# A change to a kernel

A Trainium2 kernel in raw Bass. Each change is traced through the code before it is run; then its result is given, and at the end why.

## The inputs

From the reference program:

~~~python
kernel_name = 'mk_hybrid_d1_jaxref_r8_d9f480'
~~~

The reference program's inputs, by name, type and shape:

~~~text
L0_attn_a_x: float32 [1, 2048, 128]
L0_attn_a_W_Q: float32 [128, 128]
L0_attn_a_W_K: float32 [128, 128]
L0_attn_a_W_V: float32 [128, 128]
L0_attn_a_W_O: float32 [128, 128]
L0_attn_b_w_qkv: float32 [384, 128]
L0_attn_b_w_out: float32 [128, 128]
L0_ffn_W_r: float32 [128, 128]
L0_ffn_W_k: float32 [128, 128]
L0_ffn_W_v: float32 [128, 128]
L0_ffn_mu_r: float32 [128]
L0_ffn_mu_k: float32 [128]
~~~

## The kernel

This version passes the check below. Parts that the changes do not touch are left out, as marked.

~~~python
from contextlib import ExitStack
from collections import namedtuple
from itertools import zip_longest
from math import factorial, floor
import numpy as np
import concourse.bass as bass
from concourse import mybir
F32 = mybir.dt.float32
BF16 = mybir.dt.bfloat16
F32R = mybir.dt.float32r
I32 = mybir.dt.int32
ALU = mybir.AluOpType
ACT = mybir.ActivationFunctionType
AX = mybir.AxisListType
P = 128
T = 2048
D = 128
H = 16
HD = D // H
TILES = T // P
CH = 512
NCH = T // CH
TPC = CH // P
G = H // 4
PAIRS = H // 2
EPS = 1e-5
HALVES = 2
PRODUCTS = HALVES * HALVES
POS_ROWS = 4
CONST_ROWS = POS_ROWS + HALVES
STRIDE, PROD_ROW, SHIFT_ROW = 8, 4, 56
SIDE = 64
BOUND = 30.0
SHIFT = -32.0
UNDERFLOW = 104.0
FAR_GROUPS = 2
LOG2_E, LN2_HIGH, LN2_LOW = 1.4426950408889634, 0.693359375, -2.12194440054690583e-4
TO_INTEGER = 1.5 * 2.0 ** 23
LEAST = -87.0
V1 = HD + 1
WARM_UP = 1
KEEP = 4
W_Q, W_K, W_V, W_O, W_R, W_KK, W_VV, W_QKV, W_OUT, MU_R, MU_K = (
    0, 128, 256, 384, 512, 640, 768, 896, 1280, 1408, 1409)
N_W = 1410
W_FIRST = W_O
C_ID, C_SAME, C_TRI, C_BLK, C_HM, C_CQ, C_SQ, C_CK, C_SK = 0, 128, 256, 384, 512, 528, 656, 784, 912
N_C = 1040
C_FIRST = C_BLK
B_ID, B_TRI = 0, 128
N_B = 256
def program(nc, x_in, w_in, c_in, cb_in, krow_in, qrow_in, out):
    with ExitStack() as ctx:
        def sb(name, shape, dt):
            return ctx.enter_context(nc.sbuf_tensor(name, shape, dt))
        def sem(name):
            return ctx.enter_context(nc.semaphore(name))
        ps = ctx.enter_context(nc.psum_tensor("ps", [P, 8, CH], F32))
# ... lines 59 to 81 left out
        negmax = sb("negmax", [P, H * TILES], F32)
        omu = sb("omu", [P, 2], F32)
        rden = sb("rden", [P, TILES * H], F32)
        parts_last = sb("parts_last", [P, 2, HALVES, CH], F32)
        with ExitStack() as rows:
            def row_tensor(name):
                return rows.enter_context(nc.sbuf_tensor(name, [P, PAIRS, CH], F32R))
            qr = [row_tensor(f"qr{n}") for n in range(NCH)]
            kr = [row_tensor(f"kr{n}") for n in range(NCH - 1)]
            with nc.sbuf_tensor("parts_mid", [P, 2, 2, HALVES, CH], F32) as parts_mid:
# ... lines 92 to 95 left out
        scr = sb("scr", [P, 16 * T], F32)
        xt_a = probs[:, 0:T]
        xh_a = probs[:, T:2 * T]
        area = [scr[:, T * i:T * (i + 1)] for i in range(13)]
        (att_t, xh, prev_r, prev_k, mix_rt, mix_k, relu_k, kact, gate_r, spare, xt_b, q_tmp, qft) = area
        k_rot, k_exp, k_relu, k_feat = gate_r, spare, relu_k, kact
        q_rot, q_exp, q_relu, q_feat = prev_r, prev_k, mix_rt, mix_k
        heads_out = mix_k
        k_tmp = att_t
        xt_f = scr[:, 13 * T:14 * T + 1]
        vb = scr[:, 14 * T + 8:14 * T + 8 + TILES * (D + 1)].rearrange("p (t n) -> p t n", t=TILES)
        kvb = scr[:, 15 * T + CH:15 * T + CH + D + H]
        w_mu = scr[:, 15 * T + 2 * CH:15 * T + 2 * CH + 2 * D].rearrange("p (i n) -> p i n", i=2)
        nmt = probs[:, 0:2 * P].rearrange("p (a q) -> p a q", a=2)
        far_x, far_n, far_p, far_probs = (probs[:, 2 * CH * i:2 * CH * (i + 1)].rearrange("p (h q) -> p h q", h=2) for i in range(1, 5))
        far_ot = probs[:, 10 * CH:11 * CH]
        nmp = probs[:, 2 * P:6 * P].rearrange("p (a i q) -> p a i q", a=2, i=HALVES)
        kc = nc.dram_tensor("kc", [NCH, 2, PAIRS, CONST_ROWS, CH], F32, kind="Internal").ap()
        qc = nc.dram_tensor("qc", [NCH, 2, PAIRS, CONST_ROWS, CH], F32, kind="Internal").ap()
        ms = nc.dram_tensor("ms", [2, P, HALVES, P], F32, kind="Internal").ap()
        def sems(names):
            return [sem(s) for s in names.split()]
        x_loaded = [sem(f"x_loaded{n}") for n in range(NCH)]
        x_again = [sem(f"x_again{n}") for n in range(NCH)]
        rows_loaded = [[[sem(f"{m}_rows_loaded{n}_{side}") for side in range(2)] for m in "qk"] for n in range(NCH)]
# ... lines 121 to 123 left out
        w_loaded, w_rest, c_loaded, c_rest, cb_loaded, stored = sems("w_loaded w_rest c_loaded c_rest cb_loaded stored")
        ln1_ready = [sem(f"ln1_ready{n}") for n in range(NCH)]
        pool_ready, dve_step = sems("pool_ready dve_step")
        ln_var, ln_rstd, ln_shift, xh_ready, xt_psum, xt_ready = (
            [sem(f"{s}{i}") for i in range(4)] for s in ("ln_var", "ln_rstd", "ln_shift", "xh_ready", "xt_psum", "xt_ready"))
# ... lines 129 to 135 left out
        s_done, exp_done, mask_done, pv_done, ot_ready, o_recip, o_norm = sems(
            "s_done exp_done mask_done pv_done ot_ready o_recip o_norm")
        att_ready, y_psum, y_added = sems("att_ready y_psum y_added")
        mu_ready, shifted, mixed, fk_psum, fr_psum, relu_ready, gate_ready, kact_ready, fv_psum, f_added = sems(
            "mu_ready shifted mixed fk_psum fr_psum relu_ready gate_ready kact_ready fv_psum f_added")
# ... lines 141 to 143 left out
        ident = cs[:, C_ID:C_ID + P]
        block = ctx.enter_context(nc.Block())
        def live(c, pair, kb):
            reach = floor((2 * BOUND + UNDERFLOW) * 2.0 ** (pair + 1)) + 1
            return max(0, P * kb - CH * c), min(CH, P * (kb + 1) - 1 + reach - CH * c)
        def pair_blocks(c, pair):
            diagonal = [(TPC * c + j, *live(c, pair, TPC * c + j)) for j in range(TPC)]
            diagonal[0] = (TPC * c, 0, CH)
            full = [(kb, *live(c, pair, kb)) for kb in range(TPC * c) if live(c, pair, kb)[1] > 0]
            if not full:
                return diagonal
            mixed_in = min(TPC - 1, len(full))
            order = [b for pair_of in zip(diagonal, full[:mixed_in]) for b in pair_of]
            return order + diagonal[mixed_in:] + full[mixed_in:]
        def far_blocks(c, pair):
            near = {kb: w1 for kb, _, w1 in pair_blocks(c, pair)}
            return [(kb, near.get(kb, 0)) for kb in range(TPC * (c + 1)) if near.get(kb, 0) < CH]
        Unit = namedtuple("Unit", "c g i lane n last blocks masked step masks")
        ORDER = ((1, 1), (1, 2), (1, 3), (0, 0), (0, 1), (0, 2), (0, 3), (1, 0), (2, 1), (2, 2), (2, 3), (2, 0), (3, 1), (3, 2), (3, 0), (3, 3))
        def units_of(group, lane):
            c, g = group
            both = list(zip_longest(*(pair_blocks(c, 2 * g + u) for u in range(2))))
            return [(c, g, i, lane, i == len(both) - 1, blocks) for i, blocks in enumerate(both)]
        plan = []
# ... lines 168 to 174 left out
        ends = [unit for unit in plan if unit.last]
        place = {(unit.c, unit.g): k for k, unit in enumerate(ends)}
        TURN, SCALE = 1, 2
        assert all(b.n - a.n >= SCALE for a, b in zip(ends, ends[1:]))
        STEPS = plan[-1].step + sum(b is not None for b in plan[-1].blocks)
        def step_of(unit, u):
            return unit.step + (u if unit.blocks[0] else 0)
        def steps_with(unit):
            return unit.step + sum(b is not None for b in unit.blocks)
        def probs_slot(unit):
            i = unit.n
            if i % 4 == 1:
                return x[:, :, :].rearrange("p t d -> p (t d)").rearrange("p (h q) -> p h q", h=4)
            k = (0, 0, 1, 2)[i % 4]
            return probs[:, k * 4 * CH:(k + 1) * 4 * CH].rearrange("p (h q) -> p h q", h=4)
        def at_least(eng, s, count):
            if count > 0:
                eng.wait_ge(s, count)
        def cols(n):
            return slice(CH * n, CH * (n + 1))
        def tiles(n):
            return slice(TPC * n, TPC * (n + 1))
        def ln_apply(engine, waits, l, n, dst):
            waits.wait_ge(ln_rstd[l], n + 1)
            for j in range(TPC):
                ins = engine.tensor_scalar(dst[:, P * j:P * (j + 1)], x[:, TPC * n + j, :], negmean[:, n, j:j + 1],
                                           rstd[:, n, j:j + 1], ALU.add, ALU.mult)
            ins.then_inc(xh_ready[l] if l != LN1 else ln1_ready[n], 1)
        def each(*stages):
            for stage in stages:
                for n in range(NCH):
                    stage(n)
        def in_turn(*stages):
            for n in range(NCH + len(stages) - 1):
                for i, stage in enumerate(stages):
                    if stage and 0 <= n - i < NCH:
                        stage(n - i)
        def but_first(stage):
            return lambda n: stage(n) if n else None
        def trail(first, second):
            for n in range(NCH + 1):
                if n < NCH:
                    first(n)
                if n:
                    second(n - 1)
        def low(n):
            return n
        def high(n):
            return 4 + n
        LN1, LN2, LN3, LN4 = range(4)
        ROW_LOADS = 16 * PRODUCTS
        CONST_LOADS = 16 * 2 * 2
        ZEROED = {(1, 1): 1, (0, 0): 2, (2, 1): 3, (2, 0): 4, (3, 0): 5, (3, 1): 6}
        @block.sync
        def _(sp):
            xd = x_in.rearrange("(t p) d -> p t d", p=P)
            def load_x(n):
                sp.dma_start(x[:, tiles(n), :], xd[:, tiles(n), :]).then_inc(x_loaded[n], 16)
            def wait_zeroed(n, m, sides):
                if (n, m) == (0, 1):
                    sp.wait_ge(first_zeroed, 1)
                elif (n, m) == (1, 0):
                    for side in sides:
                        sp.wait_ge(*((first_zeroed, 2), (half_zeroed, 1))[side])
                else:
                    sp.wait_ge(zeroed, ZEROED[n, m])
# ... lines 241 to 258 left out
            def copy_constants(i, a, b, m):
                dst, src = ((qc, qrow_in), (kc, krow_in))[m]
                sp.dma_start(dst[a:b].rearrange("n s j r t -> (n s j) (r t)"),
                             src[a:b].rearrange("n j t -> (n j) t")).then_inc(const_copied[i], 16)
            FIRST = ((0, 1), (1, 0), (1, 1))
# ... lines 264 to 288 left out
            for m in range(2):
                constant_rows(NCH - 1, m)
                for side in range(2):
                    product_rows(NCH - 1, m, side)
            sp.wait_ge(flag_ready, 1)
            small = sp.value_load(flag[0:1, 0:1], min_val=0, max_val=1)
            with sp.If(small == 0):
                for n in range(NCH):
                    sp.wait_ge(const_loaded[n][0], CONST_LOADS)
                sp.wait_ge(g_parts, 2)
                sp.dma_start(ms.rearrange("a p i q -> p a (i q)"), nmp.rearrange("p a i q -> p a (i q)")).then_inc(g_stored, 16)
                sp.wait_ge(g_stored, 16)
                for s in range(2):
                    a = SIDE * s + SHIFT_ROW
                    for n in range(NCH):
                        sp.dma_start(qr[n][a:a + HALVES, :, :].bitcast(F32).rearrange("i j (b q) -> i (j b) q", q=P),
                                     ms[s, 32 * n:32 * (n + 1)].rearrange("p i q -> i p q")).then_inc(g_rows, 16)
            sp.wait_ge(pv_done, 4 + 1 + max(unit.n for unit in plan if unit.n % 4 == 1))
            for n in range(NCH):
                sp.dma_start(x[:, tiles(n), :], xd[:, tiles(n), :]).then_inc(x_again[n], 16)
            od = out.rearrange("(t p) d -> p t d", p=P)
            for n in range(NCH):
                sp.wait_ge(f_added, NCH + n + 1)
                sp.dma_start(od[:, tiles(n), :], x[:, tiles(n), :]).then_inc(stored, 16)
            sp.wait_ge(stored, 16 * NCH)
        @block.gpsimd
        def _(pool):
            nc.gpsimd.memset(neghalf[:], -0.5).then_inc(pool_ready, 1)
            nc.gpsimd.memset(kr[1].bitcast(F32)[:, :, :], 0.0).then_inc(zeroed, 1)
            pool.wait_ge(pool_ready, 1)
            def rstd_of(l, n):
                pool.wait_ge(ln_var[l], n + 1)
                nc.gpsimd.tensor_tensor(rstd[:, n], veps[:, n], neghalf[:], ALU.pow).then_inc(ln_rstd[l], 1)
            def shift_of(l, n):
                rstd_of(l, n)
                pool.wait_ge(ln_rstd[l], n + 1)
                nc.gpsimd.tensor_tensor(shift_by[:, n], negmean[:, n], rstd[:, n], ALU.mult).then_inc(ln_shift[l], 1)
            def shift(f, n):
                pool.wait_ge(xt_ready[(LN2, LN4)[f]], n + 1)
                nc.gpsimd.tensor_scalar(prev_r[:, cols(n)], xt_f[:, cols(n)], omu[:, 0:1], 0.0, ALU.mult, ALU.add).then_inc(shifted, 1)
            def turned_qk(n):
                for s, (a, b) in enumerate(((q_rot, q_tmp), (k_rot, k_tmp))):
                    pool.wait_ge((rot_parts_q, rot_parts_k)[s], n + 1)
                    nc.gpsimd.tensor_tensor(a[:, cols(n)], a[:, cols(n)], b[:, cols(n)], ALU.add).then_inc(rot_ready, 1)
            for n in range(NCH):
                rstd_of(LN1, n)
# ... lines 335 to 340 left out
            for n in range(1, NCH - 1):
                for m in range(2):
                    for side in range(2):
                        pool.wait_ge(rows_loaded[n][m][side], ROW_LOADS)
            nc.gpsimd.memset(kr[3].bitcast(F32)[:, :, :], 0.0).then_inc(zeroed, 1)
            each(lambda n: shift_of(LN2, n), lambda n: shift(0, n))
            each(lambda n: shift_of(LN3, n))
            for n in range(NCH - 1):
                turned_qk(n)
            each(lambda n: shift_of(LN4, n), lambda n: shift(1, n))
        @block.scalar
        def _(act):
            act.wait_ge(pool_ready, 1)
            nc.scalar.activation(warm[:, 0:1], neghalf[:, 0:1], ACT.Exp).then_inc(exp_done, 3)
            for z, pairs in ((kr[0], PAIRS), (qr[1], PAIRS // 2)):
                nc.scalar.activation(z[:, 0:pairs, :].rearrange("p j t -> p (j t)"),
                                     neghalf[:, 0:1].broadcast_to([P, pairs * CH]), ACT.Copy, scale=0.0).then_inc(first_zeroed, 1)
            def turned(psum, ready, n, bank, dst):
                act.wait_ge(psum, n + 1)
                nc.scalar.copy(dst, ps[:, bank, :]).then_inc(ready, 1)
            def take_high(n, s):
                act.wait_ge(qk_psum, 2 * n + s + 1)
                nc.scalar.activation(parts[n][s][0].bitcast(F32R), ps[:, 4 + 2 * s + n % 2, :], ACT.Copy,
                                     scale=(float(HD) ** -0.5, 1.0)[s]).then_inc(hi_ready, 1)
            def take_xt(n):
                turned(xt_psum[LN1], xt_ready[LN1], n, 0, xt_a[:, cols(n)])
            def take_values(n):
                act.wait_ge(v_psum, n + 1)
                act.wait_ge(vaug_ready, 1)
                nc.scalar.copy(vaug[:, tiles(n), 0:H * V1].rearrange("p t (h v) -> p t h v", h=H)[:, :, :, 0:HD],
                               ps[:, 2 + n % 2, :].rearrange("p (t h v) -> p t h v", t=TPC, h=H)).then_inc(v_ready[n % 2], 1)
# ... lines 372 to 382 left out
            def exps(unit):
                slot = probs_slot(unit)
                act.wait_ge(pv_done, unit.n + 1)
                for u, block in enumerate(unit.blocks):
                    if block:
                        _, w0, w1 = block
                        n = step_of(unit, u)
                        act.wait_ge(s_done, n + 1)
                        b = 2 * (n % 3)
                        nc.scalar.activation(slot[:, 2 * u:2 * u + 2, w0:w1], ps[:, b:b + 2, w0:w1], ACT.Exp).then_inc(exp_done, 1)
            for unit in plan:
                exps(unit)
            def ln_act(l, n):
                act.wait_ge(ln_shift[l], n + 1)
                for j in range(TPC):
                    t = TPC * n + j
                    ins = nc.scalar.activation(xh[:, P * t:P * (t + 1)], x[:, t, :], ACT.Identity,
                                               bias=shift_by[:, n, j:j + 1], scale=rstd[:, n, j:j + 1])
                ins.then_inc(xh_ready[l], 1)
            def load_table(f):
                nc.scalar.activation(warm[:, 0:1], neghalf[:, 0:1], f)
            def relu(f, n):
                act.wait_ge(fk_psum, NCH * f + n + 1)
                nc.scalar.activation(relu_k[:, cols(n)], ps[:, high(n), :], ACT.Relu).then_inc(relu_ready, 1)
            def gate(f, n):
                act.wait_ge(fr_psum, NCH * f + n + 1)
                nc.scalar.activation(gate_r[:, cols(n)], ps[:, low(n), :], ACT.Sigmoid).then_inc(gate_ready, 1)
            def take_v(n):
                act.wait_ge(bv_psum, n + 1)
                nc.scalar.copy(vb[:, tiles(n), 0:D], ps[:, high(n), :].rearrange("p (t d) -> p t d", t=TPC)).then_inc(bv_ready, 1)
            def feature_parts(s, n):
                src, e, r = ((q_rot, q_exp, q_relu), (k_rot, k_exp, k_relu))[s]
                act.wait_ge(*((rot_ready, 2 * n + s + 1) if n < NCH - 1 else (rot_last, s + 1)))
                nc.scalar.activation(e[:, cols(n)], src[:, cols(n)], ACT.Exp).then_inc(feat_act, 1)
                nc.scalar.activation(r[:, cols(n)], src[:, cols(n)], ACT.Relu).then_inc(feat_act, 1)
            def turned_f(f, n):
                l = (LN2, LN4)[f]
                turned(xt_psum[l], xt_ready[l], n, low(n), xt_f[:, 1 + CH * n:1 + CH * (n + 1)])
            def last_gate(n):
                gate(0, n)
                if n == NCH - 1:
                    load_table(ACT.Exp)
            load_table(ACT.Sigmoid)
            ln_act(LN2, 0)
            turned_f(0, 0)
            in_turn(but_first(lambda n: ln_act(LN2, n)), but_first(lambda n: turned_f(0, n)), lambda n: relu(0, n), last_gate, None,
                    lambda n: ln_act(LN3, n),
                    lambda n: turned(xt_psum[LN3], xt_ready[LN3], n, low(n), xt_b[:, cols(n)]))
            trail(lambda n: [feature_parts(s, n) for s in range(2)], take_v)
            each(lambda n: turned(qft_psum, qft_ready, n, low(n), qft[:, cols(n)]),
                 lambda n: turned(nt_psum, nt_ready, n, low(n), att_t[:, cols(n)]))
# ... lines 434 to 436 left out
        def _(dve):
            steps = [0]
            def then(ins):
                steps[0] += 1
                ins.then_inc(dve_step, 1)
                dve.wait_ge(dve_step, steps[0])
            def ln_stats(l, n):
                for j in range(TPC):
                    steps[0] += 1
                    nc.vector.bn_stats(stats[:, n, j, :], x[:, TPC * n + j, :]).then_inc(dve_step, 1)
                for j in range(TPC):
                    dve.wait_ge(dve_step, steps[0] - TPC + 1 + j)
                    ins = nc.vector.bn_aggr(mv[:, n, j, :], stats[:, n, j, :])
                then(ins)
                nc.vector.tensor_scalar(negmean[:, n], mv[:, n, :, 0], -1.0, None, ALU.mult)
                nc.vector.tensor_scalar(veps[:, n], mv[:, n, :, 1], EPS, None, ALU.add).then_inc(ln_var[l], 1)
            def ln1_stats(n):
                dve.wait_ge(x_loaded[n], 16)
                ln_stats(LN1, n)
            def ln1_apply(n):
                if n % 2 == 0:
                    ln_apply(nc.vector, dve, LN1, n, xh_a[:, cols(n)])
            def low_half(n, s):
                dve.wait_ge(hi_ready, 2 * n + s + 1)
                nc.vector.scalar_tensor_tensor(parts[n][s][1], ps[:, 4 + 2 * s + n % 2, :], (float(HD) ** -0.5, 1.0)[s],
                                               parts[n][s][0], ALU.mult, ALU.subtract).then_inc(parts_ready, 1)
            def take_values(n):
                dve.wait_ge(v_psum, n + 1)
                nc.vector.tensor_copy(vaug[:, tiles(n), 0:H * V1].rearrange("p t (h v) -> p t h v", h=H)[:, :, :, 0:HD],
                                      ps[:, 2 + n % 2, :].rearrange("p (t h v) -> p t h v", t=TPC, h=H)).then_inc(v_ready[n % 2], 1)
# ... lines 467 to 522 left out
                def go(ins):
                    g_steps[0] += 1
                    ins.then_inc(g_step, 1)
                    dve.wait_ge(g_step, g_steps[0])
# ... lines 527 to 552 left out
            def turn_sums(k):
                dve.wait_ge(pv_done, 4 + ends[k].n + 1)
                at_least(dve, o_norm, k)
                nc.vector.transpose(ot[:], ps[:, 6 + ends[k].lane, :]).then_inc(ot_ready, 1)
            def scale(k):
                c, g = ends[k].c, ends[k].g
                for m in range(2):
                    if k == (place[0, 0], 0)[m]:
                        for side in range(2):
                            dve.wait_ge(rows_loaded[0][m][side], ROW_LOADS)
                dve.wait_ge(ot_ready, k + 1)
                sums = ot[:, :].rearrange("p (b r) -> p b r", r=32)
                if c > 0 and g < FAR_GROUPS:
                    then(nc.vector.tensor_tensor(summed[:], sums[:, :, 0:V1], far[:, FAR_GROUPS * (c - 1) + g], ALU.add))
                    sums = summed
                nc.vector.reciprocal(o_inv[:], sums[:, :, HD]).then_inc(o_recip, 1)
                dve.wait_ge(o_recip, k + 1)
                nc.vector.tensor_tensor(att[:, cols(c)].rearrange("p (b r) -> p b r", r=32)[:, :, HD * g:HD * (g + 1)], sums[:, :, 0:HD],
                                        o_inv[:].unsqueeze(2).broadcast_to([P, 4 * TPC, HD]), ALU.mult).then_inc(o_norm, 1)
                if k == max(place[c, i] for i in range(G)):
                    dve.wait_ge(o_norm, k + 1)
                    nc.vector.transpose(att_t[:, cols(c)], att[:, cols(c)]).then_inc(att_ready, 1)
            def follow(unit):
                if unit.masked:
                    w0 = unit.blocks[0][1]
                    slot = probs_slot(unit)[:, :, w0:w0 + P]
                    dve.wait_ge(exp_done, 3 + steps_with(unit))
                    nc.vector.tensor_tensor(slot, slot, cs[:, C_TRI:C_TRI + P].unsqueeze(1).broadcast_to([P, 4, P]),
                                            ALU.min).then_inc(mask_done, 1)
                for k, end in enumerate(ends):
                    if unit.n == end.n + TURN:
                        turn_sums(k)
                    if unit.n == end.n + SCALE:
                        scale(k)
            for unit in plan:
                follow(unit)
            turn_sums(len(ends) - 1)
            scale(len(ends) - 1)
            dve.wait_ge(c_rest, 16)
            dve.wait_ge(w_rest, 16)
            nc.vector.tensor_scalar(omu[:, :], w[:, MU_R:MU_K + 1], -1.0, 1.0, ALU.mult, ALU.add).then_inc(dve_step, 1)
            steps[0] += 1
            dve.wait_ge(dve_step, steps[0])
            nc.vector.memset(vb[:, :, D:D + 1], 1.0)
            nc.vector.memset(xt_f[:, 0:1], 0.0)
            nc.vector.tensor_scalar(w_mu[:, 0], w[:, W_KK:W_KK + D], w[:, MU_K:MU_K + 1], None, ALU.mult)
            nc.vector.tensor_scalar(w_mu[:, 1], w[:, W_KK:W_KK + D], omu[:, 1:2], None, ALU.mult).then_inc(mu_ready, 1)
            def add_y(n):
                dve.wait_ge(x_again[n], 16)
                dve.wait_ge(y_psum, n + 1)
                nc.vector.tensor_tensor(x[:, tiles(n), :], ps[:, high(n), :].rearrange("p (t d) -> p t d", t=TPC), x[:, tiles(n), :],
                                        ALU.add).then_inc(y_added, 1)
                dve.wait_ge(y_added, n + 1)
                ln_stats(LN2, n)
            def mix_r(f, n):
                dve.wait_ge(shifted, NCH * f + n + 1)
                nc.vector.scalar_tensor_tensor(mix_rt[:, cols(n)], xt_f[:, 1 + CH * n:1 + CH * (n + 1)], w[:, MU_R:MU_R + 1],
                                               prev_r[:, cols(n)], ALU.mult, ALU.add).then_inc(mixed, 1)
            def k_squared(f, n):
                dve.wait_ge(relu_ready, NCH * f + n + 1)
                nc.vector.scalar_tensor_tensor(kact[:, cols(n)], ps[:, high(n), :], 0.0, relu_k[:, cols(n)],
                                               ALU.max, ALU.mult).then_inc(kact_ready, 1)
            def add_mix(f, n, l):
                dve.wait_ge(gate_ready, NCH * f + n + 1)
                dve.wait_ge(fv_psum, NCH * f + n + 1)
                then(nc.vector.tensor_tensor(gate_r[:, cols(n)], ps[:, high(n), :], gate_r[:, cols(n)], ALU.mult))
                nc.vector.tensor_tensor(x[:, tiles(n), :], x[:, tiles(n), :], gate_r[:, cols(n)].rearrange("p (t d) -> p t d", t=TPC),
                                        ALU.add).then_inc(f_added, 1)
                if l is not None:
                    dve.wait_ge(f_added, NCH * f + n + 1)
                    ln_stats(l, n)
            def rope(s, n):
                rot, tmp_all, bank, c_cos, c_sin = ((q_rot, q_tmp, high(n), C_CQ, C_SQ), (k_rot, k_tmp, low(n), C_CK, C_SK))[s]
                dve.wait_ge((bq_psum, bk_psum)[s], n + 1)
                a = ps[:, bank, :].rearrange("p (t h e) -> p t h e", t=TPC, h=H)
                cos, sin = (cs[:, c0 + HD * TPC * n:c0 + HD * TPC * (n + 1)].rearrange("p (t e) -> p t e", t=TPC).unsqueeze(2)
                            for c0 in (c_cos, c_sin))
                r, tmp = (z[:, cols(n)].rearrange("p (t h e) -> p t h e", t=TPC, h=H) for z in (rot, tmp_all))
                e = HD // 2
                nc.vector.tensor_tensor(r, a, cos.broadcast_to([P, TPC, H, HD]), ALU.mult)
                nc.vector.tensor_tensor(tmp[:, :, :, 0:e], a[:, :, :, e:], sin[:, :, :, 0:e].broadcast_to([P, TPC, H, e]), ALU.mult)
                nc.vector.tensor_tensor(tmp[:, :, :, e:], a[:, :, :, 0:e], sin[:, :, :, e:].broadcast_to([P, TPC, H, e]),
                                        ALU.mult).then_inc((rot_parts_q, rot_parts_k)[s], 1)
                if n == NCH - 1:
                    dve.wait_ge((rot_parts_q, rot_parts_k)[s], NCH)
                    nc.vector.tensor_tensor(rot[:, cols(n)], rot[:, cols(n)], tmp_all[:, cols(n)], ALU.add).then_inc(rot_last, 1)
            def features(n):
                for s, (e, r, feat) in enumerate(((q_exp, q_relu, q_feat), (k_exp, k_relu, k_feat))):
                    dve.wait_ge(feat_act, 4 * n + 2 * s + 2)
                    nc.vector.scalar_tensor_tensor(feat[:, cols(n)], e[:, cols(n)], 1.0, r[:, cols(n)],
                                                   ALU.min, ALU.add).then_inc(feat_ready, 1)
            each(add_y)
            trail(lambda n: (mix_r(0, n), k_squared(0, n)), lambda n: add_mix(0, n, LN3))
            for n in range(NCH + 2):
                if n < NCH:
                    rope(0, n)
                    rope(1, n)
# ... lines 650 to 652 left out
            nc.vector.tensor_tensor(kvb[:, 0:D], ps[:, high(0), 0:D], cs[:, C_BLK:C_BLK + D], ALU.mult)
            nc.vector.tensor_scalar(kvb[:, D:D + H], cs[:, C_HM:C_HM + H], ps[:, high(0), D:D + 1], None, ALU.mult).then_inc(kv_ready, 1)
            def divide(n):
                dve.wait_ge(n_psum, n + 1)
# ... lines 657 to 663 left out
            def add_y2(n):
                dve.wait_ge(y2_psum, n + 1)
                nc.vector.tensor_tensor(x[:, tiles(n), :], ps[:, high(n), :].rearrange("p (t d) -> p t d", t=TPC), x[:, tiles(n), :],
                                        ALU.add).then_inc(y2_added, 1)
                dve.wait_ge(y2_added, n + 1)
                ln_stats(LN4, n)
# ... lines 670 to 673 left out
        def _(pe):
            def turn(src, bank, done):
                for j in range(TPC):
                    ins = nc.tensor.transpose(ps[:, bank, P * j:P * (j + 1)], src[:, P * j:P * (j + 1)], ident)
                ins.then_inc(done, 1)
            def natural(bank, src, c0):
                for j in range(TPC):
                    ins = nc.tensor.matmul(ps[:, bank, P * j:P * (j + 1)], src[:, P * j:P * (j + 1)], w[:, c0:c0 + D],
                                           start=True, stop=True)
                return ins
            def turn_ln1(n):
                pe.wait_ge(ln1_ready[n], 1)
                at_least(pe, xt_ready[LN1], n)
                turn(xh_a[:, cols(n)], 0, xt_psum[LN1])
            def query_or_key(n, s):
                pe.wait_ge(xt_ready[LN1], n + 1)
                if n >= 2:
                    pe.wait_ge(parts_ready, 2 * (n - 2) + s + 1)
                nc.tensor.matmul(ps[:, 4 + 2 * s + n % 2, :], w[:, (W_Q, W_K)[s]:(W_Q, W_K)[s] + D], xt_a[:, cols(n)],
                                 start=True, stop=True).then_inc(qk_psum, 1)
            def values(n):
                at_least(pe, v_ready[n % 2], n // 2)
                natural(2 + n % 2, xt_a[:, cols(n)], W_V).then_inc(v_psum, 1)
            def gram_products():
                for i, c0 in enumerate((W_Q, W_K)):
                    ins = nc.tensor.matmul(ps[:, 1, P * i:P * (i + 1)], w[:, c0:c0 + D], w[:, c0:c0 + D], start=True, stop=True)
                ins.then_inc(gram_psum, 1)
            def fourth_powers():
                pe.wait_ge(gram_ready, 1)
                for i in range(2):
                    ins = nc.tensor.matmul(ps[:, 1, P * i:P * (i + 1)], gram[:, i, :], gram[:, 1 - i, :], start=True, stop=True)
                ins.then_inc(turns_psum, 1)
            def sum_of_heads():
                pe.wait_ge(fourth_ready, 1)
                nc.tensor.matmul(ps[0:1, 1, 0:P], fourth[:, :], cs[:, C_SAME:C_SAME + P], start=True, stop=True).then_inc(bound_psum, 1)
# ... lines 709 to 714 left out
            def wait_rows(n, m, side):
                if (n, m, side) not in rows_seen:
                    rows_seen.add((n, m, side))
                    pe.wait_ge(const_loaded[n][m], CONST_LOADS)
                    pe.wait_ge(rows_loaded[n][m][side], ROW_LOADS)
            def keep_clock(count, bank):
                for _ in range(count):
                    nc.tensor.matmul(ps[:, bank, 0:2 * P], cb[:, B_ID:B_ID + P], cb[:, 0:2 * P], start=True, stop=True)
            def turn_ahead(n):
                if n + 1 < NCH:
                    turn_ln1(n + 1)
# ... lines 726 to 797 left out
            def score(unit, u):
                if unit is None or unit.blocks[u] is None:
                    return
                kb, w0, w1 = unit.blocks[u]
                n = step_of(unit, u)
                wait_rows(unit.c, 0, unit.g // 2)
                wait_rows(kb // TPC, 1, unit.g // 2)
                pe.wait_ge(exp_done, n + 1)
                for v in range(2):
                    a, j = SIDE * v, 2 * unit.g + u
                    ins = nc.tensor.matmul(ps[:, 2 * (n % 3) + v, w0:w1],
                                           kr[kb // TPC][a:a + SIDE, j, P * (kb % TPC):P * (kb % TPC + 1)],
                                           qr[unit.c][a:a + SIDE, j, w0:w1], start=True, stop=True)
                ins.then_inc(s_done, 1)
            def weigh(unit):
                if unit.i == 0:
                    ended = [place[e.c, e.g] for e in ends if e.lane == unit.lane and e.n < unit.n]
                    if ended:
                        pe.wait_ge(ot_ready, 1 + max(ended))
                pe.wait_ge(exp_done, 3 + steps_with(unit))
                if unit.masked:
                    pe.wait_ge(mask_done, unit.masks + 1)
                for v in range(4):
                    if unit.blocks[v // 2]:
                        kb, w0, w1 = unit.blocks[v // 2]
                        h = 4 * unit.g + v
                        ins = nc.tensor.matmul(ps[32 * v:32 * v + V1, 6 + unit.lane, w0:w1], vaug[:, kb, V1 * h:V1 * (h + 1)],
                                               probs_slot(unit)[:, v, w0:w1],
                                               start=(unit.i == 0), stop=unit.last, skip_group_check=True)
                ins.then_inc(pv_done, 1)
            pe.wait_ge(v_ready[0], NCH // 2)
            pe.wait_ge(v_ready[1], NCH // 2)
            pe.wait_ge(parts_ready, 2 * NCH)
            nc.tensor.matmul(ps[:, 6, 0:2 * P], cb[:, B_ID:B_ID + P], cb[:, 0:2 * P], start=True, stop=True).then_inc(branched, 1)
            keep_clock(KEEP, 6)
            for unit in plan[:2]:
# ... lines 834 to 837 left out
                if unit.n:
                    weigh(plan[unit.n - 1])
                score(ahead, 1)
            weigh(plan[-1])
            def stage(ready, free):
                for s, count in (ready, free):
                    at_least(pe, s, count)
            def project(n):
                stage((att_ready, n + 1), (ot_ready, G * NCH) if n == 3 else (exp_done, 3 + STEPS))
                natural(high(n), att_t[:, cols(n)], W_O).then_inc(y_psum, 1)
            def turn_ln2(n):
                stage((xh_ready[LN2], n + 1), (exp_done, 3 + STEPS))
                turn(xh[:, cols(n)], low(n), xt_psum[LN2])
            def mix_k_in(f, n):
                stage((xt_ready[(LN2, LN4)[f]], n + 1), ((y_added, y2_added)[f], n + 1))
                pe.wait_ge(mu_ready, 1)
                for i in range(2):
                    ins = nc.tensor.matmul(ps[:, high(n), :], w_mu[:, i], xt_f[:, CH * n + 1 - i:CH * (n + 1) + 1 - i],
                                           start=(i == 0), stop=(i == 1))
                ins.then_inc(fk_psum, 1)
            def mix_r_in(f, n):
                stage((mixed, NCH * f + n + 1), (xt_ready[(LN2, LN4)[f]], n + 1))
                ins = natural(low(n), mix_rt[:, cols(n)], W_R)
                ins.then_inc(fr_psum, 1)
            def mix_out(f, n):
                stage((kact_ready, NCH * f + n + 1), (kact_ready, NCH * f + n + 1))
                natural(high(n), kact[:, cols(n)], W_VV).then_inc(fv_psum, 1)
            def turn_ln3(n):
                stage((xh_ready[LN3], n + 1), (gate_ready, n + 1))
                turn(xh[:, cols(n)], low(n), xt_psum[LN3])
            def q_b(n):
                stage((xt_ready[LN3], n + 1), (f_added, n + 1))
                natural(high(n), xt_b[:, cols(n)], W_QKV).then_inc(bq_psum, 1)
            def k_b(n):
                stage((xt_ready[LN3], n + 1), (xt_ready[LN3], n + 1))
                natural(low(n), xt_b[:, cols(n)], W_QKV + D).then_inc(bk_psum, 1)
            def v_b(n):
                stage((xt_ready[LN3], n + 1), (rot_parts_q, n + 1))
                natural(high(n), xt_b[:, cols(n)], W_QKV + 2 * D).then_inc(bv_psum, 1)
            def turn_q(n):
                stage((feat_ready, 2 * n + 1), (rot_parts_k, n + 1))
                turn(q_feat[:, cols(n)], low(n), qft_psum)
            def summarize(n):
                stage((feat_ready, 2 * n + 2), (bv_ready, n + 1))
                for j in range(TPC):
                    t = TPC * n + j
                    ins = nc.tensor.matmul(ps[:, high(0), 0:D + 1], k_feat[:, P * t:P * (t + 1)], vb[:, t, :],
                                           start=(t == 0), stop=(t == TILES - 1))
                if n == NCH - 1:
                    ins.then_inc(kv_psum, 1)
            def numerators(n):
                stage((kv_ready, 1), (qft_ready, NCH))
                for j in range(TPC):
                    t = TPC * n + j
                    ins = nc.tensor.matmul(ps[:, t // 2, t % 2 * (CH // 2):t % 2 * (CH // 2) + D + H], qft[:, P * t:P * (t + 1)],
                                           kvb[:, 0:D + H], start=True, stop=True)
                ins.then_inc(n_psum, 1)
            def turn_heads(n):
                stage((n_ready, n + 1), (n_ready, n // 2 + 1))
                turn(heads_out[:, cols(n)], low(n), nt_psum)
            def project_b(n):
                stage((nt_ready, n + 1), (n_ready, high(n) // 2 + 1))
                natural(high(n), att_t[:, cols(n)], W_OUT).then_inc(y2_psum, 1)
            def turn_ln4(n):
                stage((xh_ready[LN4], n + 1), (nt_ready, n + 1))
                turn(xh[:, cols(n)], low(n), xt_psum[LN4])
            pe.wait_ge(w_rest, 16)
            for n in range(NCH - 1):
                project(n)
            project(NCH - 1)
            turn_ln2(0)
            mix_k_in(0, 0)
            def mix_rv(f, n):
                mix_r_in(f, n)
                mix_out(f, n)
            in_turn(but_first(turn_ln2), but_first(lambda n: mix_k_in(0, n)), lambda n: mix_rv(0, n), None, None, turn_ln3, lambda n: (q_b(n), k_b(n)))
            each(v_b, lambda n: (turn_q(n), summarize(n)),
                 numerators)
            for n in range(NCH - 1):
# ... lines 917 to 928 left out
    def high(a):
        return (np.ascontiguousarray(a, f).view(np.uint32) & np.uint32(0xFFFFF000)).view(f)
    def bits(a):
        return (np.ascontiguousarray(a, f).view(np.uint32) >> np.uint32(16)).astype(np.uint16)
# ... lines 933 to 957 left out
def kernel(L0_attn_a_x, L0_attn_a_W_Q, L0_attn_a_W_K, L0_attn_a_W_V, L0_attn_a_W_O, L0_attn_b_w_qkv, L0_attn_b_w_out,
# ... lines 959 to 974 left out
    args = [nc.dram_tensor(name, a.shape, mybir.dt.from_np(a.dtype), kind="ExternalInput").ap() for name, a in arrays.items()]
    out = nc.dram_tensor("out_y", (T, D), F32, kind="ExternalOutput").ap()
# ... lines 977 to 980 left out
~~~

## The check

Each version is built for the chip and then run in the instruction-level simulator with its race detector on. The run must end, and the outputs must be finite and agree with the reference within bounds. A version can fail by a data race, a semaphore race, a deadlock, NaN or inf, wrong values, a read of memory that it has not written, or a refusal by the build. The simulator fills memory that was never written with NaN and refuses most reads of bytes that still belong to an earlier tile. The race detector takes semaphore waits and drains, with what follows from them, as order. Queue order serves between TensorE's matmuls and transposes, except in the row-tile case below; on another engine it does not order a compute instruction's write after an earlier compute instruction's read, whatever the distance. It also counts as data races, when nothing orders them, two engines on one PSUM bank and 32-partition quadrant, reads included; two matmuls from different row tiles of one tiling mode into one bank and quadrant; and two Pool instructions in which different Q7 cores both read or both write the same 16 partitions, the cores being counted from each operand's start partition. A wait on an engine's compute instruction covers its earlier compute instructions. Most reads of SBUF or PSUM bytes last written under another tensor's name are refused, padding included.

## Change 1, to the kernel above

~~~diff
--- before.py
+++ after.py
@@ -96,16 +96,16 @@
         scr = sb("scr", [P, 16 * T], F32)
         xt_a = probs[:, 0:T]
         xh_a = probs[:, T:2 * T]
-        area = [scr[:, T * i:T * (i + 1)] for i in range(13)]
-        (att_t, xh, prev_r, prev_k, mix_rt, mix_k, relu_k, kact, gate_r, spare, xt_b, q_tmp, qft) = area
+        xt_f = scr[:, 2 * T:3 * T + 1]
+        area = [scr[:, T * i:T * (i + 1)] for i in range(2)] + [scr[:, T * i + 8:T * (i + 1) + 8] for i in range(3, 14)]
+        (att_t, xh, prev_r, mix_rt, mix_k, relu_k, kact, gate_r, spare, xt_b, q_tmp, qft, prev_k) = area
         k_rot, k_exp, k_relu, k_feat = gate_r, spare, relu_k, kact
         q_rot, q_exp, q_relu, q_feat = prev_r, prev_k, mix_rt, mix_k
         heads_out = mix_k
         k_tmp = att_t
-        xt_f = scr[:, 13 * T:14 * T + 1]
         vb = scr[:, 14 * T + 8:14 * T + 8 + TILES * (D + 1)].rearrange("p (t n) -> p t n", t=TILES)
         kvb = scr[:, 15 * T + CH:15 * T + CH + D + H]
-        w_mu = scr[:, 15 * T + 2 * CH:15 * T + 2 * CH + 2 * D].rearrange("p (i n) -> p i n", i=2)
+        w_mu = negmax[:, :].rearrange("p (i n) -> p i n", i=2)
         nmt = probs[:, 0:2 * P].rearrange("p (a q) -> p a q", a=2)
         far_x, far_n, far_p, far_probs = (probs[:, 2 * CH * i:2 * CH * (i + 1)].rearrange("p (h q) -> p h q", h=2) for i in range(1, 5))
         far_ot = probs[:, 10 * CH:11 * CH]
@@ -175,16 +175,25 @@
         ends = [unit for unit in plan if unit.last]
         place = {(unit.c, unit.g): k for k, unit in enumerate(ends)}
         TURN, SCALE = 1, 2
+        X_BACK = 8
+        TILE_AT, TAKEN_AT = (2, 4, 6, 8), 9
+        ASIDE = {9: (0, 0), 10: (0, 1), 12: (0, 2), 13: (1, 0), 14: (1, 1), 15: (1, 2)}
+        ASIDES = 3
+        assert all(ends[k].i >= TAKEN_AT for k in ASIDE)
         assert all(b.n - a.n >= SCALE for a, b in zip(ends, ends[1:]))
         STEPS = plan[-1].step + sum(b is not None for b in plan[-1].blocks)
         def step_of(unit, u):
             return unit.step + (u if unit.blocks[0] else 0)
         def steps_with(unit):
             return unit.step + sum(b is not None for b in unit.blocks)
+        def in_x(unit):
+            return unit.n % 4 == 1 and place[unit.c, unit.g] < X_BACK
         def probs_slot(unit):
             i = unit.n
+            if in_x(unit):
+                return x[:, :, :].rearrange("p t d -> p (t d)").rearrange("p (h q) -> p h q", h=4)
             if i % 4 == 1:
-                return x[:, :, :].rearrange("p t d -> p (t d)").rearrange("p (h q) -> p h q", h=4)
+                return parts_last[:, :, :, :].rearrange("p m i q -> p (m i) q")
             k = (0, 0, 1, 2)[i % 4]
             return probs[:, k * 4 * CH:(k + 1) * 4 * CH].rearrange("p (h q) -> p h q", h=4)
         def at_least(eng, s, count):
@@ -303,7 +312,7 @@
                     for n in range(NCH):
                         sp.dma_start(qr[n][a:a + HALVES, :, :].bitcast(F32).rearrange("i j (b q) -> i (j b) q", q=P),
                                      ms[s, 32 * n:32 * (n + 1)].rearrange("p i q -> i p q")).then_inc(g_rows, 16)
-            sp.wait_ge(pv_done, 4 + 1 + max(unit.n for unit in plan if unit.n % 4 == 1))
+            sp.wait_ge(pv_done, 4 + 1 + max(unit.n for unit in plan if in_x(unit)))
             for n in range(NCH):
                 sp.dma_start(x[:, tiles(n), :], xd[:, tiles(n), :]).then_inc(x_again[n], 16)
             od = out.rearrange("(t p) d -> p t d", p=P)
@@ -343,7 +352,10 @@
                     for side in range(2):
                         pool.wait_ge(rows_loaded[n][m][side], ROW_LOADS)
             nc.gpsimd.memset(kr[3].bitcast(F32)[:, :, :], 0.0).then_inc(zeroed, 1)
-            each(lambda n: shift_of(LN2, n), lambda n: shift(0, n))
+            for n in range(ASIDES):
+                rstd_of(LN2, n)
+            shift_of(LN2, NCH - 1)
+            shift(0, NCH - 1)
             each(lambda n: shift_of(LN3, n))
             for n in range(NCH - 1):
                 turned_qk(n)
@@ -383,6 +395,10 @@
             def exps(unit):
                 slot = probs_slot(unit)
                 act.wait_ge(pv_done, unit.n + 1)
+                if unit.n == min(other.n for other in plan if other.n % 4 == 1 and not in_x(other)):
+                    for m in range(2):
+                        for side in range(2):
+                            act.wait_ge(rows_loaded[NCH - 1][m][side], ROW_LOADS)
                 for u, block in enumerate(unit.blocks):
                     if block:
                         _, w0, w1 = block
@@ -393,7 +409,7 @@
             for unit in plan:
                 exps(unit)
             def ln_act(l, n):
-                act.wait_ge(ln_shift[l], n + 1)
+                act.wait_ge(ln_shift[l], 1 if l == LN2 else n + 1)
                 for j in range(TPC):
                     t = TPC * n + j
                     ins = nc.scalar.activation(xh[:, P * t:P * (t + 1)], x[:, t, :], ACT.Identity,
@@ -418,16 +434,27 @@
             def turned_f(f, n):
                 l = (LN2, LN4)[f]
                 turned(xt_psum[l], xt_ready[l], n, low(n), xt_f[:, 1 + CH * n:1 + CH * (n + 1)])
-            def last_gate(n):
-                gate(0, n)
-                if n == NCH - 1:
-                    load_table(ACT.Exp)
+            def turned_b(n):
+                turned(xt_psum[LN3], xt_ready[LN3], n, low(n), xt_b[:, cols(n)])
             load_table(ACT.Sigmoid)
-            ln_act(LN2, 0)
-            turned_f(0, 0)
-            in_turn(but_first(lambda n: ln_act(LN2, n)), but_first(lambda n: turned_f(0, n)), lambda n: relu(0, n), last_gate, None,
-                    lambda n: ln_act(LN3, n),
-                    lambda n: turned(xt_psum[LN3], xt_ready[LN3], n, low(n), xt_b[:, cols(n)]))
+            for n in range(ASIDES):
+                relu(0, n)
+            gate(0, 0)
+            gate(0, 1)
+            ln_act(LN2, 3)
+            gate(0, 2)
+            turned_f(0, 3)
+            ln_act(LN3, 0)
+            relu(0, 3)
+            turned_b(0)
+            ln_act(LN3, 1)
+            turned_b(1)
+            gate(0, 3)
+            load_table(ACT.Exp)
+            ln_act(LN3, 2)
+            turned_b(2)
+            ln_act(LN3, 3)
+            turned_b(3)
             trail(lambda n: [feature_parts(s, n) for s in range(2)], take_v)
             each(lambda n: turned(qft_psum, qft_ready, n, low(n), qft[:, cols(n)]),
                  lambda n: turned(nt_psum, nt_ready, n, low(n), att_t[:, cols(n)]))
@@ -572,6 +599,40 @@
                 if k == max(place[c, i] for i in range(G)):
                     dve.wait_ge(o_norm, k + 1)
                     nc.vector.transpose(att_t[:, cols(c)], att[:, cols(c)]).then_inc(att_ready, 1)
+            def add_y(n, bank):
+                dve.wait_ge(x_again[n], 16)
+                dve.wait_ge(y_psum, n + 1)
+                nc.vector.tensor_tensor(x[:, tiles(n), :], ps[:, bank, :].rearrange("p (t d) -> p t d", t=TPC), x[:, tiles(n), :],
+                                        ALU.add).then_inc(y_added, 1)
+                dve.wait_ge(y_added, n + 1)
+                ln_stats(LN2, n)
+            def mixes(n, bank):
+                dve.wait_ge(xt_psum[LN2], n + 1)
+                nc.vector.tensor_copy(xt_f[:, 1 + CH * n:1 + CH * (n + 1)], ps[:, bank, :]).then_inc(xt_ready[LN2], 1)
+                dve.wait_ge(xt_ready[LN2], n + 1)
+                now, last = xt_f[:, 1 + CH * n:1 + CH * (n + 1)], xt_f[:, cols(n)]
+                nc.vector.tensor_scalar(prev_r[:, cols(n)], last, omu[:, 0:1], None, ALU.mult)
+                then(nc.vector.tensor_scalar(mix_k[:, cols(n)], last, omu[:, 1:2], None, ALU.mult))
+                then(nc.vector.scalar_tensor_tensor(mix_k[:, cols(n)], now, w[:, MU_K:MU_K + 1], mix_k[:, cols(n)], ALU.mult, ALU.add))
+                nc.vector.scalar_tensor_tensor(mix_rt[:, cols(n)], now, w[:, MU_R:MU_R + 1], prev_r[:, cols(n)],
+                                               ALU.mult, ALU.add).then_inc(mixed, 1)
+            def weights_of_mixes():
+                dve.wait_ge(c_rest, 16)
+                dve.wait_ge(w_rest, 16)
+                then(nc.vector.tensor_scalar(omu[:, :], w[:, MU_R:MU_K + 1], -1.0, 1.0, ALU.mult, ALU.add))
+                nc.vector.memset(xt_f[:, 0:1], 0.0)
+                nc.vector.tensor_scalar(w_mu[:, 0], w[:, W_KK:W_KK + D], w[:, MU_K:MU_K + 1], None, ALU.mult)
+                nc.vector.tensor_scalar(w_mu[:, 1], w[:, W_KK:W_KK + D], omu[:, 1:2], None, ALU.mult).then_inc(mu_ready, 1)
+            def aside(k):
+                turn, n = ASIDE[k]
+                bank = 6 + 1 - ends[k].lane
+                if turn:
+                    mixes(n, bank)
+                else:
+                    if n == 0:
+                        weights_of_mixes()
+                    add_y(n, bank)
+                    ln_apply(nc.vector, dve, LN2, n, xh[:, cols(n)])
             def follow(unit):
                 if unit.masked:
                     w0 = unit.blocks[0][1]
@@ -584,28 +645,15 @@
                         turn_sums(k)
                     if unit.n == end.n + SCALE:
                         scale(k)
+                if place[unit.c, unit.g] in ASIDE and unit.i == TAKEN_AT:
+                    aside(place[unit.c, unit.g])
             for unit in plan:
                 follow(unit)
             turn_sums(len(ends) - 1)
             scale(len(ends) - 1)
-            dve.wait_ge(c_rest, 16)
-            dve.wait_ge(w_rest, 16)
-            nc.vector.tensor_scalar(omu[:, :], w[:, MU_R:MU_K + 1], -1.0, 1.0, ALU.mult, ALU.add).then_inc(dve_step, 1)
-            steps[0] += 1
-            dve.wait_ge(dve_step, steps[0])
             nc.vector.memset(vb[:, :, D:D + 1], 1.0)
-            nc.vector.memset(xt_f[:, 0:1], 0.0)
-            nc.vector.tensor_scalar(w_mu[:, 0], w[:, W_KK:W_KK + D], w[:, MU_K:MU_K + 1], None, ALU.mult)
-            nc.vector.tensor_scalar(w_mu[:, 1], w[:, W_KK:W_KK + D], omu[:, 1:2], None, ALU.mult).then_inc(mu_ready, 1)
-            def add_y(n):
-                dve.wait_ge(x_again[n], 16)
-                dve.wait_ge(y_psum, n + 1)
-                nc.vector.tensor_tensor(x[:, tiles(n), :], ps[:, high(n), :].rearrange("p (t d) -> p t d", t=TPC), x[:, tiles(n), :],
-                                        ALU.add).then_inc(y_added, 1)
-                dve.wait_ge(y_added, n + 1)
-                ln_stats(LN2, n)
             def mix_r(f, n):
-                dve.wait_ge(shifted, NCH * f + n + 1)
+                dve.wait_ge(shifted, f + (n + 1 if f else 1))
                 nc.vector.scalar_tensor_tensor(mix_rt[:, cols(n)], xt_f[:, 1 + CH * n:1 + CH * (n + 1)], w[:, MU_R:MU_R + 1],
                                                prev_r[:, cols(n)], ALU.mult, ALU.add).then_inc(mixed, 1)
             def k_squared(f, n):
@@ -641,9 +689,17 @@
                     dve.wait_ge(feat_act, 4 * n + 2 * s + 2)
                     nc.vector.scalar_tensor_tensor(feat[:, cols(n)], e[:, cols(n)], 1.0, r[:, cols(n)],
                                                    ALU.min, ALU.add).then_inc(feat_ready, 1)
-            each(add_y)
-            trail(lambda n: (mix_r(0, n), k_squared(0, n)), lambda n: add_mix(0, n, LN3))
-            for n in range(NCH + 2):
+            for n in range(ASIDES):
+                k_squared(0, n)
+            add_y(3, high(3))
+            for n in range(ASIDES):
+                add_mix(0, n, LN3)
+            mix_r(0, 3)
+            k_squared(0, 3)
+            rope(0, 0)
+            rope(1, 0)
+            add_mix(0, 3, LN3)
+            for n in range(1, NCH + 2):
                 if n < NCH:
                     rope(0, n)
                     rope(1, n)
@@ -814,6 +870,9 @@
                     ended = [place[e.c, e.g] for e in ends if e.lane == unit.lane and e.n < unit.n]
                     if ended:
                         pe.wait_ge(ot_ready, 1 + max(ended))
+                    if place[unit.c, unit.g] - 1 in ASIDE:
+                        turn, n = ASIDE[place[unit.c, unit.g] - 1]
+                        pe.wait_ge((y_added, xt_ready[LN2])[turn], n + 1)
                 pe.wait_ge(exp_done, 3 + steps_with(unit))
                 if unit.masked:
                     pe.wait_ge(mask_done, unit.masks + 1)
@@ -825,6 +884,24 @@
                                                probs_slot(unit)[:, v, w0:w1],
                                                start=(unit.i == 0), stop=unit.last, skip_group_check=True)
                 ins.then_inc(pv_done, 1)
+            def aside(unit):
+                k = place[unit.c, unit.g]
+                if k not in ASIDE or unit.i not in TILE_AT:
+                    return
+                turn, n = ASIDE[k]
+                j = TILE_AT.index(unit.i)
+                if j == 0:
+                    pe.wait_ge(ot_ready, k)
+                    pe.wait_ge(*((att_ready, n + 1), (xh_ready[LN2], n + 1))[turn])
+                    pe.wait_ge(w_rest, 16)
+                tile = ps[:, 6 + 1 - unit.lane, P * j:P * (j + 1)]
+                src = slice(CH * n + P * j, CH * n + P * (j + 1))
+                if turn:
+                    ins = nc.tensor.transpose(tile, xh[:, src], ident)
+                else:
+                    ins = nc.tensor.matmul(tile, att_t[:, src], w[:, W_O:W_O + D], start=True, stop=True)
+                if j == TPC - 1:
+                    ins.then_inc((y_psum, xt_psum[LN2])[turn], 1)
             pe.wait_ge(v_ready[0], NCH // 2)
             pe.wait_ge(v_ready[1], NCH // 2)
             pe.wait_ge(parts_ready, 2 * NCH)
@@ -838,6 +915,7 @@
                 if unit.n:
                     weigh(plan[unit.n - 1])
                 score(ahead, 1)
+                aside(unit)
             weigh(plan[-1])
             def stage(ready, free):
                 for s, count in (ready, free):
@@ -850,6 +928,10 @@
                 turn(xh[:, cols(n)], low(n), xt_psum[LN2])
             def mix_k_in(f, n):
                 stage((xt_ready[(LN2, LN4)[f]], n + 1), ((y_added, y2_added)[f], n + 1))
+                if f == 0 and n < ASIDES:
+                    stage((mixed, n + 1), (exp_done, 3 + STEPS))
+                    nc.tensor.matmul(ps[:, high(n), :], w[:, W_KK:W_KK + D], mix_k[:, cols(n)], start=True, stop=True).then_inc(fk_psum, 1)
+                    return
                 pe.wait_ge(mu_ready, 1)
                 for i in range(2):
                     ins = nc.tensor.matmul(ps[:, high(n), :], w_mu[:, i], xt_f[:, CH * n + 1 - i:CH * (n + 1) + 1 - i],
@@ -901,16 +983,25 @@
             def turn_ln4(n):
                 stage((xh_ready[LN4], n + 1), (nt_ready, n + 1))
                 turn(xh[:, cols(n)], low(n), xt_psum[LN4])
-            pe.wait_ge(w_rest, 16)
-            for n in range(NCH - 1):
-                project(n)
-            project(NCH - 1)
-            turn_ln2(0)
-            mix_k_in(0, 0)
             def mix_rv(f, n):
                 mix_r_in(f, n)
                 mix_out(f, n)
-            in_turn(but_first(turn_ln2), but_first(lambda n: mix_k_in(0, n)), lambda n: mix_rv(0, n), None, None, turn_ln3, lambda n: (q_b(n), k_b(n)))
+            def qk_b(n):
+                q_b(n)
+                k_b(n)
+            for n in range(ASIDES):
+                mix_k_in(0, n)
+            project(3)
+            for n in range(ASIDES):
+                mix_rv(0, n)
+            turn_ln2(3)
+            mix_k_in(0, 3)
+            turn_ln3(0)
+            qk_b(0)
+            mix_rv(0, 3)
+            for n in range(1, NCH):
+                turn_ln3(n)
+                qk_b(n)
             each(v_b, lambda n: (turn_q(n), summarize(n)),
                  numerators)
             for n in range(NCH - 1):
~~~

### Trace

1. The hunks, in order.
- Layout: `xt_f` moves to `scr` 2T..3T+1; eleven areas become `T*i+8` for i=3..13; `prev_k` goes last; `w_mu` becomes `negmax`.
- Plan: constants, `in_x`, and a `parts_last` slot for units with n%4==1 and place >= 8.
- Sync: `x_again` waits only for `in_x` units.
- Pool: `rstd_of(LN2)` for n=0..2, then shift_of and shift for n=3 only.
- ACT: waits for `rows_loaded[3]`; post-plan order rewritten.
- DVE: `add_y`, `mixes`, `weights_of_mixes`, `aside` during the plan; new tail order.
- PE: extra wait in `weigh`, `aside` tiles in bank 7-lane, `mix_k_in` through `mix_k`, new tail order.

2. Layout. Thirteen names meet 2+11 areas: prev_r 3T+8, mix_rt 4T+8, mix_k 5T+8, relu_k 6T+8, up to prev_k 13T+8..14T+8. `vb` starts at 14T+8 and ends at 15T+24, below `kvb` at 15T+512. `w_mu` needs 256 floats; `negmax` has H*TILES=256. No overlap.

3. Does `scr` share bytes with live rows? `rows` closes before `scr` is allocated. Each row tensor is 8*512 = 4096 floats = 2T, so qr0=0..2T, qr1=2T..4T, qr2=4T..6T, qr3=6T..8T, and the kr tensors follow. In ORDER, c=0 ends at k=6, c=1 at k=7, c=2 at k=11. Plan-time writes are att_t and xh (qr0, k>=6), xt_f (qr1, first at k=9), prev_r (qr1), mix_rt and mix_k (qr2, k>=13). `mixes` handles n<=2, so mix_k ends at 5T+8+1536 < 6T, and prev_r's eight floats past 4T belong to chunk 3. DVE has waited on later `pv_done` values, which cover PE's earlier scores. The old `w_mu` at 15T+1024 would have met the last row area; the new one does not.

4. `negmax` is written at k=9, i=9. Its users are in omitted lines. The printed names tie it to the row bound before the plan; nothing printed reads it inside the plan. `then(...)` on omu precedes the write and covers DVE's own earlier reads.

5. `parts_last` as a slot: 2*2*512 floats = four heads by 512, right shape. Are the row DMAs still reading it? ACT waits all four `rows_loaded[3][m][side]` at 64, every product DMA's full count. The first such unit is in k=8. Row loading for chunk 3 depends on `zeroed`, whose last printed increment comes from Pool after rows 1 and 2, not after plan work; product_rows and constant_rows are omitted. Later reuse is at distance 4: `pv_done >= n+1` means unit n-4 weighed. `in_x` covers k<=7, and Sync waits 4+1+n of the last one, so x reloads only after its probabilities were read.

6. Do the asides reach i=9? Group k=14 is (3,0). Pair 1 has reach 657: 128kb+127+657-1536>0 gives kb>=6, six full blocks plus four diagonal = ten, last i=9. Pair 0 has fewer. c=2, g=2 or 3 has 12. c=3, g=1 has at least 15. The assertion holds with equality at k=14.

7. PE aside, k=9: `ot_ready >= 9` means turn_sums(0..8), so the other bank is read out. TURN ran at i=0; the first tile goes at i=2. `att_ready >= 1` came at k=6. For k=12, `att_ready >= 3` needs scale(11), which DVE runs at i=1 of group 12; turn_sums(11) there needs the last weigh of 11, issued by PE in iteration i=0. No cycle. Alternate lanes are needed; the lane line is omitted, but project's special `ot_ready` wait for high(3)=7 fits k=15 in lane 1, and k=14 in lane 0.

8. Could the next group's weigh overwrite bank 7-lane early? It waits `y_added` or `xt_ready[LN2]` at n+1. DVE reaches those at i=9, after PE's fourth tile at i=8. While PE may stall in weigh of group k+1 i=0, DVE needs only `y_psum`/`xt_psum`, `x_again`, Pool's rstd and, at the first aside, `c_rest` and `w_rest`, none behind PE. Closed for k=14 too: its i=9 unit still belongs to group 14, and its exp needs scores already issued.

9. PSUM bits: aside tiles use `start=True` on full width; weigh's i==0 again has start. They lie in different banks from the open accumulation, so as the Trainium skill's PSUM page has it, the clearing stays in the other 2 KiB bank. Safe.

10. DVE data chain. add_y waits its own `y_added` before ln_stats. ln_apply waits `ln_rstd`; Pool waited `ln_var`, which follows negmean. In mixes, xt_f is waited through `xt_ready`; `last` needs element CH*n, from the memset (n=0) or the previous mix. prev_r is covered by the two `then` waits before the mix_rt op; mix_k is covered each time. The DVE page warns of stale same-engine reads; every one here has a wait.

11. Mixed incrementers: `xh_ready[LN2]` gets three from DVE, the fourth from ACT after `ln_shift >= 1`, itself after `ln_var` 4. `xt_ready[LN2]` gets three from DVE, the fourth from ACT after turn_ln2(3), which PE issues after mixed 3. No wait for 1..3 can be met by ACT's. `shifted`: one for f=0, then 1+n+1; agrees.

12. Tail, middle trip. PE: mix_k_in 0..2 write banks 4,5,6 after `exp_done` 3+STEPS; bank 6 was last read by mixes(2), covered by mixed 3. project(3) writes bank 7 after `ot_ready` 16. mix_rv 0..2 need kact 0..2, which DVE does first. turn_ln2(3) needs ACT ln_act(LN2,3), after gates 0 and 1, whose `fr_psum` exists. add_y(3) gives `ln_var` 4, so Pool proceeds.

13. Tail, last trips. Pool's shift(0,3) needs `xt_ready` 4 from turned_f, after gate 2; ACT then waits `ln_shift[LN3]` 1, given after that shift. PE mix_k_in(0,3), turn_ln3(0), qk_b(0) have no wait on `relu_ready` itself; ACT does relu(0,3) then turned_b(0). DVE mix_r(0,3), k_squared(0,3) precede rope 0, so mix_rv(0,3) passes. Does turned_b(1) before gate(0,3) block? turn_ln3(1) wants `gate_ready` 2 and follows mix_rv(0,3), which needs no gate. turn_ln3(2) wants 3 gates. No cycle.

14. WAR in the tail: ln_act(LN3,0) rewrites xh chunk 0; DVE's add_mix came after `xt_psum` waits, so the aside transposes are finished. rope(1,0) rewrites att_t chunk 0, read before `y_psum` 1. q_feat overwrites mix_k after fk_psum's chain. gate_r chunk 0 was read before `f_added` 1, waited. Bank 4 for q_b(0) is freed by `f_added`; bank 0 by `gate_ready` then `xt_ready[LN3]`.

15. The DVE rope loop starts at 1 with n=0's ropes hoisted. Lines 650-652 are omitted; a bound of NCH+2 suits features(n-2), which does nothing at n=0.

16. Arithmetic: W_KK^T(mu*now+(1-mu)*last) equals the two w_mu products, and `mix_k` uses omu[:,1:2] and MU_K. Values agree.

17. Weighing: no fault found. The riskiest new access is ACT's write of `parts_last`, closed by `act.wait_ge(rows_loaded[NCH - 1][m][side], ROW_LOADS)`; next is the shared bank 7-lane, closed by the added weigh wait. Residual risk lies in omitted users of `negmax` and `parts_last` and the omitted lane line. The forecast is that it passes.

Verdict before the run: it passes the check (chance of passing: 82 in 100).

### Result

The version passed the check. It also gave the right result on a Trainium2 chip.

## Why change 1 passed

A near version deadlocked:

~~~text
DeadlockException: Deadlock detected!
simulate(): machine quiescent with 29 timeline(s) still parked — deadlock:
  core 0 I-1170: parked on SemWait { wait: SyncWait { sync_type: semaphore, id: 158, ant_name: Some("ln_shift1"), wait_mode: sem_ge_imm, wait_value: Some(4), wait_reg: None }, receive_overhead_ns: 8 }
  core 0 I-264: parked on SemWait { wait: SyncWait { sync_type: semaphore, id: 218, ant_name: Some("f_added"), wait_mode: sem_ge_imm, wait_value: Some(5), wait_reg: None }, receive_overhead_ns: 0 }
[cut]
~~~

From that version to this one:

~~~diff
--- before.py
+++ after.py
@@ -410,5 +410,5 @@
                 exps(unit)
             def ln_act(l, n):
-                act.wait_ge(ln_shift[l], n + 1)
+                act.wait_ge(ln_shift[l], 1 if l == LN2 else n + 1)
                 for j in range(TPC):
                     t = TPC * n + j
~~~

The place most easily broken is the LN2 handshake between Pool and ACT. Before the change Pool ran `shift_of(LN2, n)` for all four n, so `ln_shift[LN2]` reached 4. Now Pool runs `rstd_of(LN2, n)` for n = 0, 1, 2, which increments only `ln_rstd[LN2]`, and then one `shift_of(LN2, NCH - 1)`. `ln_shift[LN2]` ends at 1, while `ln_rstd[LN2]` still reaches 4 and satisfies the wait inside `shift_of`. ACT calls `ln_act(LN2, 3)` once, and `1 if l == LN2 else n + 1` makes it wait for that single increment. `ln_var[LN2]` at 4 precedes it, so chunk 3's statistics are in place.

The near version kept `n + 1`, which is 4. Its message shows I-1170 parked on `ln_shift1` (LN2 is 1) with value 4, a count that the code never supplies. I-264, parked on `f_added` at 5, fits Sync's output wait `NCH + n + 1` for n = 0 and is likely a consequence: ACT never applies LN2 to chunk 3, so the second feed-forward never starts.

The deciding rule comes from the code's counts and the message: a wait must not ask for more increments than are issued.

The trace in hindsight. Step 11 decided it: it gives the fourth `xh_ready[LN2]` to ACT "after `ln_shift >= 1`, itself after ln_var 4", and step 12 adds "add_y(3) gives `ln_var` 4, so Pool proceeds". Step 11 did not spell out that the old count of 4 would be unreachable. Step 9 is inexact: only the projection tiles pass `start=True`, the LN2 turns call `nc.tensor.transpose` with no printed start flag, and each tile covers 128 of the bank's 512 columns. Its conclusion stands, because the tiles lie in the other bank.

Step 7's lane placement is inferred from project's wait, and step 12 uses it for bank 6. Step 3's remark on the old `w_mu` meeting "the last row area", steps 4 and 5 on `negmax` and `parts_last`, and step 15's "Lines 650-652 are omitted" also rest on left-out lines. In this run the simulator reported no fault from any of these, and the chip run gave the right result.

To carry over. When a change drops some iterations of a stage that increments a semaphore, recount the total increments and compare every remaining wait whose threshold is computed from the loop index.
